# A change to a kernel

A Trainium2 kernel in raw Bass. Each change is traced through the code before it is run; then its result is given, and at the end why.

## The inputs

The reference program's inputs, by name, type and shape:

~~~text
L0_attn_a_x: float32 [2, 1024, 128]
L0_attn_a_wq: float32 [128, 1024]
L0_attn_a_wk: float32 [128, 256]
L0_attn_a_wv: float32 [128, 256]
L0_attn_a_wo: float32 [1024, 128]
L0_attn_b_W_qkv: float32 [128, 3072]
L0_attn_b_W_out: float32 [1024, 128]
L0_ffn_wqkv: float32 [2, 128, 1536]
L0_ffn_q_scale: float32 [2, 64]
L0_ffn_k_scale: float32 [2, 64]
L0_ffn_wo: float32 [2, 512, 128]
L0_ffn_ln_g: float32 [2, 128]
L0_ffn_ln_b: float32 [2, 128]
L0_ffn_w1: float32 [2, 128, 682]
L0_ffn_b1: float32 [2, 682]
L0_ffn_w2: float32 [2, 341, 128]
L0_ffn_b2: float32 [2, 128]
L1_attn_a_w_qkv: float32 [128, 384]
L1_attn_a_b_qkv: float32 [384]
L1_attn_a_w_proj: float32 [128, 128]
L1_attn_a_b_proj: float32 [128]
L1_attn_b_ln1_g: float32 [128]
L1_attn_b_ln1_b: float32 [128]
L1_attn_b_Wqkv: float32 [128, 384]
L1_attn_b_bqkv: float32 [384]
L1_attn_b_Wo: float32 [128, 128]
L1_attn_b_bo: float32 [128]
L1_attn_b_ln2_g: float32 [128]
L1_attn_b_ln2_b: float32 [128]
L1_attn_b_W1: float32 [128, 512]
L1_attn_b_b1: float32 [512]
L1_attn_b_W2: float32 [512, 128]
L1_attn_b_b2: float32 [128]
L1_ffn_gate_w: bfloat16 [32, 128]
L1_ffn_bias: float32 [32]
L1_ffn_W1: bfloat16 [32, 128, 64]
L1_ffn_W3: bfloat16 [32, 128, 64]
L1_ffn_W2: bfloat16 [32, 64, 128]
L1_ffn_sw1: bfloat16 [64, 128]
L1_ffn_sw3: bfloat16 [64, 128]
L1_ffn_sw2: bfloat16 [128, 64]
L2_attn_a_Wq: float32 [128, 128]
L2_attn_a_bq: float32 [128]
L2_attn_a_Wk: float32 [128, 128]
L2_attn_a_bk: float32 [128]
L2_attn_a_Wv: float32 [128, 128]
L2_attn_a_bv: float32 [128]
L2_attn_b_Wq: float32 [128, 128]
L2_attn_b_bq: float32 [128]
L2_attn_b_Wk: float32 [128, 128]
L2_attn_b_bk: float32 [128]
L2_attn_b_Wv: float32 [128, 128]
L2_attn_b_bv: float32 [128]
L2_attn_b_Wo: float32 [128, 128]
L2_attn_b_bo: float32 [128]
L2_ffn_W1: float32 [512, 128]
L2_ffn_b1: float32 [512]
L2_ffn_W2: float32 [128, 512]
L2_ffn_b2: float32 [128]
L2_ffn_scale: float32 []
L3_attn_a_k: float32 [1, 512, 128]
L3_attn_a_v: float32 [1, 512, 128]
L3_attn_a_scale_factor: float32 [1]
L3_attn_a_dropout_p: float32 [1]
L3_attn_b_W_dq: float32 [64, 128]
L3_attn_b_W_uq: float32 [128, 64]
L3_attn_b_W_dkv: float32 [64, 128]
L3_attn_b_W_uk: float32 [128, 64]
L3_attn_b_W_uv: float32 [128, 64]
L3_attn_b_W_o: float32 [128, 128]
L3_ffn_q_node_w: float32 [15, 128]
L3_ffn_q_node_b: float32 [15]
L3_ffn_q_w1: float32 [16, 128, 64]
L3_ffn_q_b1: float32 [16, 64]
L3_ffn_q_w2: float32 [16, 64, 128]
L3_ffn_q_b2: float32 [16, 128]
L3_ffn_k_node_w: float32 [15, 128]
L3_ffn_k_node_b: float32 [15]
L3_ffn_k_w1: float32 [16, 128, 64]
L3_ffn_k_b1: float32 [16, 64]
L3_ffn_k_w2: float32 [16, 64, 128]
L3_ffn_k_b2: float32 [16, 128]
L3_ffn_v_node_w: float32 [15, 128]
L3_ffn_v_node_b: float32 [15]
L3_ffn_v_w1: float32 [16, 128, 64]
L3_ffn_v_b1: float32 [16, 64]
L3_ffn_v_w2: float32 [16, 64, 128]
L3_ffn_v_b2: float32 [16, 128]
~~~

## The kernel

This version passes the check below. Parts that the changes do not touch are left out, as marked.

~~~python
from contextlib import ExitStack, contextmanager
import numpy as np
import concourse.bass as bass
from concourse import mybir
F32 = mybir.dt.float32
BF16 = mybir.dt.bfloat16
ALU = mybir.AluOpType
ACT = mybir.ActivationFunctionType
AX_X = mybir.AxisListType.X
P = 128
S = 1024
NT = S // P
HALF = 512
NH = S // HALF
# ... lines 15 to 18 left out
class Core:
    def __init__(self, nc, ctx, dram):
        self.nc, self.ctx, self.dram = nc, ctx, dram
        self.sems = {}
        def sb(name, shape, dt=F32):
            return ctx.enter_context(nc.sbuf_tensor(name, shape, dt))
        self.sb = sb
        self.X = sb("residual", [P, NT, P])
        self.Y = sb("normalised", [P, NT, P])
        self.H = sb("shifted", [P, NT, P])
        self.XT = sb("x_t", [P, S])
        self.QT, self.KT = sb("q_t", [P, S]), sb("k_t", [P, S])
        self.QB, self.KB = sb("q_t_bf16", [P, S], BF16), sb("k_t_bf16", [P, S], BF16)
# ... lines 32 to 42 stand in the diff
        self.HT = sb("hidden_t", [P, 4, S])
        self.rest = self.HT[:, 0:2, :]
        self.top = self.HT[:, 2, :].bitcast(BF16).rearrange("p (n s) -> p n s", n=2)
# ... lines 46 to 52 stand in the diff
        self.W1E, self.W2E = sb("w_up_eff", [P, 4, P]), sb("w_down_eff", [P, 4, P])
        self.WB = sb("w_bf16", [P, 3, P], BF16)
        self.SEL = sb("pick_rows", [GATE_ROWS, P])
        self.gcols = sb("gain_bias", [P, 4])
        self.gates = sb("gates", [P, NT, GATE_ROWS])
# ... lines 58 to 63 left out
        self.probs = sb("probs_t", [P, 3, HALF])
        self.negmax = sb("neg_max", [P, 2, 4], BF16)
        self.negmax_row = sb("neg_max_row", [P, 2, HALF], BF16)
        self.rden = sb("rden", [P, 4, 1])
        self.odd = sb("odd_scaled", [P, 9])
        self.ident, self.identb = sb("ident", [P, P]), sb("ident_bf16", [P, P], BF16)
        self.masks = sb("masks", [P, 6, P], BF16)
        self.before = sb("before", [P, P])
        self.block1 = sb("block_ones", [P, P])
        self.pick8 = sb("pick8", [P, 8, P])
        self.ones = sb("ones", [P, HALF])
        self.first = sb("first_rows", [P, 3, P], BF16)
        self.rep = sb("replicate", [P, 4, P])
        self.coef = sb("piece_coefs", [P, 4])
        self.rope64 = sb("rope64", [P, 2, S])
        self.rope8 = sb("rope8", [P, 2, S])
        self.xpos = sb("xpos", [P, 4, S])
        self.PS = ctx.enter_context(nc.psum_tensor("psum", [P, 8, HALF], F32))
    def banks(self, first, n=2):
        return self.PS[:, first:first + n, :].rearrange("p b n -> p (b n)")
    def tiles(self, first):
        return self.banks(first).rearrange("p (t d) -> p t d", d=P)
    @contextmanager
    def stage(self, *names):
# ... lines 88 to 96 left out
def one(ap, i):
    v = ap[bass.ds(i, 1)]
    names = "abcd"[:len(v.shape) - 1]
    if len(names) == 1:
        return v
    return v.rearrange(f"z {' '.join(names)} -> (z {names[0]}) {' '.join(names[1:])}")
def load_constants(c):
# ... lines 104 to 110 stand in the diff
                sp.dma_start(dst[:], src).then_inc(loaded, 16)
            sp.dma_start(c.H[:, 0:6, :], d["c_masks"]).then_inc(loaded, 16)
            sp.dma_start(c.Y[:, 0:3, :], d["c_first"]).then_inc(loaded, 16)
            sp.dma_start(c.HT[96:100, :, :], d["c_onehot"]).then_inc(loaded, 16)
        @block.vector
        def _(dve):
            dve.memset(c.ones[:, :], 1.0).then_inc(const_set, 1)
            dve.memset(c.negmax_row[:, :, :], 0.0).then_inc(const_set, 1)
            dve.memset(c.carry[0][:, :], 0.0).then_inc(const_set, 1)
            dve.memset(c.carry[1][:, :], 0.0).then_inc(const_set, 1)
            dve.wait_ge(loaded, 16 * (len(todo) + 3))
            dve.tensor_copy(c.identb[:, :], c.ident[:, :]).then_inc(const_set, 1)
            dve.tensor_copy(c.masks[:, :, :], c.H[:, 0:6, :]).then_inc(const_set, 1)
            dve.tensor_copy(c.first[:, :, :], c.Y[:, 0:3, :]).then_inc(const_set, 1)
            dve.tensor_copy(c.KS[96:100, :, :], c.HT[96:100, :, :]).then_inc(const_set, 1)
def load_x(c, b):
    with c.stage("x_loaded") as (block, loaded):
        @block.sync
        def _(sp):
            sp.dma_start(c.X[:, :, :], one(c.dram["x"], b).rearrange("(t p) d -> p t d", p=P)).then_inc(loaded, 16)
            sp.wait_ge(loaded, 16)
def store_x(c, b):
    with c.stage("x_stored") as (block, stored):
        @block.sync
        def _(sp):
            sp.dma_start(one(c.dram["out"], b).rearrange("(t p) d -> p t d", p=P), c.X[:, :, :]).then_inc(stored, 16)
            sp.wait_ge(stored, 16)
def add_to(c, target, part):
    with c.stage("added") as (block, added):
        @block.vector
        def _(dve):
            dve.tensor_tensor(target[:, :, :], target[:, :, :], part, ALU.add).then_inc(added, 1)
# ... lines 143 to 145 left out
        def _(dve):
            dve.tensor_copy(c.H[:, :, 0:64], src[:, :, 0:64]).then_inc(done, 1)
            dve.memset(c.H[0:1, 0:1, 64:P], 0.0).then_inc(done, 1)
        @block.sync
        def _(sp):
            sp.dma_start(c.H[1:P, :, 64:P], src[0:P - 1, :, 64:P]).then_inc(moved, 16)
            sp.dma_start(c.H[0:1, 1:NT, 64:P], src[P - 1:P, 0:NT - 1, 64:P]).then_inc(moved, 16)
            sp.wait_ge(moved, 32)
def norm_and_turn(c, src, norm=None, gains=None, shift=False):
    with c.stage("ln_loaded", "ln_stats_done", "ln_aggr_done", "ln_root", "ln_rstd_done",
# ... lines 156 to 158 left out
        tiles = c.tiles(0)
        if gains is not None:
            @block.sync
            def _(sp):
                sp.dma_start(c.gcols[:, 0:2], gains).then_inc(loaded, 16)
# ... lines 164 to 180 left out
        def _(pe):
            for t in range(NT):
                if norm is not None:
                    pe.wait_ge(normed, t + 1)
                pe.transpose(tiles[:, t, :], src_t[:, t, :], c.ident[:, :]).then_inc(turned, 1)
        @block.scalar
        def _(act):
# ... lines 188 to 198 left out
            for h in range(NH):
                act.wait_ge(turned, (h + 1) * (NT // NH))
                part = c.XT[:, h * HALF:(h + 1) * HALF]
                if gains is None:
                    act.activation(part, c.banks(0)[:, h * HALF:(h + 1) * HALF], ACT.Copy).then_inc(out_done, 1)
                else:
                    act.activation(part, c.banks(0)[:, h * HALF:(h + 1) * HALF], ACT.Identity,
                                   bias=c.gcols[:, 1:2], scale=c.gcols[:, 0:1]).then_inc(out_done, 1)
class Heads:
    def __init__(self, dim, n, rows, scale, mode, keys=S):
        self.dim, self.n, self.rows, self.scale, self.mode = dim, n, rows, scale, mode
        self.key_tiles = keys // P
    def v(self, c, tile, h):
        w = self.dim + 1
        return c.VA[:, tile, h * w:(h + 1) * w]
    def sees(self, q):
        return {"full": (0, self.key_tiles), "causal": (0, q + 1), "window": (max(q - 1, 0), q + 1)}[self.mode]
    def mask(self, q, k, turned):
        if self.mode == "causal" and q == k:
            return int(turned)
        if self.mode == "window":
            return (2 if q == k else 4) + int(turned)
        return None
def clear_v(c, dim=64):
    with c.stage("ones_set") as (block, ones_set):
        @block.vector
        def _(dve):
            dve.memset(c.VA[:, :, :], 0.0 if dim == 8 else 1.0).then_inc(ones_set, 1)
            if dim == 8:
                dve.wait_ge(ones_set, 1)
                dve.memset(c.VA[:, :, 8:P:32], 1.0).then_inc(ones_set, 1)
def project(c, w, heads, bias=None, rope=None, xpos=None):
    turned = rope is not None or xpos is not None
    slots = 5 if turned else 3
    with c.stage("w_loaded", "projected", "rope_one", "rope_two", "rope_sum", "squared", "norm_summed",
                 "norm_root", "norm_clip", "norm_inv", "evacuated", "v_out", "b_loaded") as \
            (block, loaded, projected, one_done, two_done, summed, squared, norm_summed, norm_root,
             norm_clip, norm_inv, evacuated, v_out, b_loaded):
# ... lines 237 to 240 left out
        def v_to(h):
            at = h * (32 if heads.dim == 8 else heads.dim + 1)
# ... lines 243 to 246 left out
        def _(sp):
            sp.dma_start(c.W[:, 0:slots, :], w).then_inc(loaded, 16)
            if bias is not None:
                cols, row = bias
                sp.dma_start(c.bcols[:, 0:slots - 1], cols).then_inc(b_loaded, 16)
                sp.dma_start(c.vbias[:, :], row.partition_broadcast(P)).then_inc(b_loaded, 16)
        @block.tensor
        def _(pe):
            pe.wait_ge(loaded, 16)
            for s in range(slots - 1):
# ... lines 257 to 259 left out
                mm.then_inc(projected, 1)
# ... lines 261 to 271 left out
            tiles = c.tiles(0)
# ... lines 273 to 276 left out
        def _(dve):
            for n, (out, _) in enumerate(outs):
                dve.wait_ge(projected, step * (n + 1))
                straight = c.banks(2 * step * n)
# ... lines 281 to 288 left out
                across = c.banks(2 * step * n + 2)
# ... lines 290 to 345 left out
def attend(c, heads, out_at):
    units = [(h, half) for h in range(heads.n) for half in range(NH)]
    QPH = HALF // P
    pitch = P // heads.n
    work = []
    for u, (h, half) in enumerate(units):
# ... lines 352 to 356 left out
    first = [min(i for i, x in enumerate(work) if x[0] == u) for u in range(len(units))] + [len(work)]
    RING = QPH + 1
    first_index = {32: 0, 64: 1, 128: 2}[pitch]
    with c.stage("rows_ready", "rows_read", "scores_ready", "probs_ready", "pv_done",
# ... lines 361 to 454 left out
        def _(dve):
# ... lines 456 to 469 left out
            def divide(u):
                h, half = units[u]
# ... lines 472 to 497 left out
def project_out(c, target, w, bias=None):
    with c.stage("wo_loaded", "ctx_turned", "ctx_out", "y_ready", "y_added") as \
            (block, loaded, turned, ctx_out, y_ready, y_added):
        @block.sync
        def _(sp):
            sp.dma_start(c.WO[:, :], w).then_inc(loaded, 16)
            if bias is not None:
                sp.dma_start(c.vbias[:, :], bias.partition_broadcast(P)).then_inc(loaded, 16)
        @block.tensor
        def _(pe):
            for t in range(NT):
                pe.transpose(c.tiles(0)[:, t, :], c.CTX[:, t, :], c.ident[:, :]).then_inc(turned, 1)
            pe.wait_ge(loaded, 32 if bias is not None else 16)
            for t in range(NT):
                if t % (NT // NH) == 0:
                    pe.wait_ge(ctx_out, t // (NT // NH) + 1)
                pe.matmul(c.tiles(2)[:, t, :], c.CT[:, t * P:(t + 1) * P], c.WO[:, :],
                          start=True, stop=True).then_inc(y_ready, 1)
        @block.scalar
        def _(act):
            for h in range(NH):
                act.wait_ge(turned, (h + 1) * (NT // NH))
                act.activation(c.CT[:, h * HALF:(h + 1) * HALF], c.PS[:, h, :], ACT.Copy).then_inc(ctx_out, 1)
        @block.vector
        def _(dve):
            if bias is not None:
                dve.wait_ge(loaded, 32)
                dve.tensor_tensor(target[:, :, :], target[:, :, :], c.vbias[:, None, :].to_broadcast([P, NT, P]),
                                  ALU.add).then_inc(y_added, 1)
                dve.wait_ge(y_added, 1)
            for h in range(NH):
# ... lines 529 to 565 stand in the diff
        project(c, one(w, pair), heads, rope=rope, xpos=xpos)
        attend(c, heads, pair_out(c))
        project_out(c, target, one(wo, pair))
def attention8(c, w, bias, mode, rope=None):
    heads = Heads(8, 4, 32, 8.0 ** -0.5, mode)
    clear_v(c, 8)
    with c.nc.Fori(0, 4) as group:
        project(c, one(w, group), heads, bias=None if bias is None else (one(bias[0], group), bias[1][bass.ds(group, 1)].rearrange("z n -> (z n)")),
                rope=rope)
        attend_four(c, heads, group)
def attend_four(c, heads, group):
    QPH = HALF // P
    ROWS, TOP = 96, 100
    items = [(j, side) for j in range(4) for side in range(2)]
    sources = ((c.QT, c.QS), (c.KT, c.KS))
    uses = []
    for u in range(NH):
        for h in range(4):
            for j in range(QPH):
                lo, hi = heads.sees(u * QPH + j)
# ... lines 586 to 589 left out
    work = []
    for u in range(NH):
        for k in range(heads.key_tiles):
            cols = [j for j in range(QPH) if heads.sees(u * QPH + j)[0] <= k < heads.sees(u * QPH + j)[1]]
            if cols:
                work.append((u, k, cols[0], cols[-1] + 1))
    first = [min(i for i, x in enumerate(work) if x[0] == u) for u in range(NH)] + [len(work)]
    with c.stage("replicated", "top_done", "rest_done", "mid_done", "pieces_done", "rows_ready", "rows_read",
# ... lines 598 to 601 left out
        def item_banks(n):
            return 2 * (n % 3)
        @block.tensor
        def _(pe):
            def replicate(n):
                j, side = items[n]
# ... lines 608 to 613 left out
            def row_scores(i):
# ... lines 615 to 789 left out
def mlp(c, target, w1, b1, w2, b2, chunks, gated, batch_weights=False):
# ... lines 791 to 796 left out
        def _(sp):
            if not batch_weights:
                sp.dma_start(W1[:, 0:n_up, :], w1).then_inc(loaded, 16)
                sp.dma_start(W2[:, 0:chunks, :], w2).then_inc(loaded, 16)
            sp.dma_start(c.bcols[:, 0:n_up], b1).then_inc(b_loaded, 16)
            sp.dma_start(c.vbias[:, :], b2.partition_broadcast(P)).then_inc(b_loaded, 16)
# ... lines 803 to 843 left out
def experts(c, i, w, w2, sel, rows, bias=None, cast=False, add_tokens=None, add_turned=None):
# ... lines 845 to 859 left out
            def _(pool):
                pool.wait_ge(loaded, 48)
                pool.tensor_copy(c.W1[:, 0:2, :], c.WB[:, 0:2, :]).then_inc(cast_done, 1)
                pool.tensor_copy(c.W2[:, 0, :], c.WB[:, 2, :]).then_inc(cast_done, 1)
# ... lines 864 to 890 left out
        def _(act):
            for h in range(NH):
                act.wait_ge(up, h + 1)
                act.activation(c.HT[:, 1, h * HALF:(h + 1) * HALF], c.PS[:, 3 * h, :],
                               ACT.Silu if ups == 2 else ACT.Relu).then_inc(acted, 1)
# ... lines 896 to 920 left out
        def _(pe):
            for t in range(NT):
                pe.transpose(c.banks(0)[0:rows, t * P:(t + 1) * P], c.gates[:, t, 0:rows],
                             c.ident[:, :]).then_inc(turned, 1)
        @block.scalar
        def _(act):
            act.wait_ge(turned, NT)
            act.activation(c.gatesT[0:rows, :], c.banks(0)[0:rows, :], ACT.Copy).then_inc(out_done, 1)
# ... lines 929 to 936 left out
        def _(sp):
            sp.dma_start(c.WB[:, 0, 0:EXPERTS], d["moe_gate"]).then_inc(loaded, 16)
            sp.dma_start(c.ebias[:, :], d["moe_bias"].partition_broadcast(P)).then_inc(loaded, 16)
        @block.gpsimd
        def _(pool):
            pool.wait_ge(loaded, 32)
            pool.tensor_copy(c.W1[:, 0, 0:EXPERTS], c.WB[:, 0, 0:EXPERTS]).then_inc(cast_done, 1)
# ... lines 944 to 963 left out
        def _(act):
            act.wait_ge(logits, 1)
            act.activation(score, c.PS[:, 0, 0:NT * EXPERTS].rearrange("p (t e) -> p t e", e=EXPERTS),
                           ACT.Sigmoid).then_inc(sigm, 1)
# ... lines 968 to 1011 left out
        def _(sp):
            sp.dma_start(c.W1[:, 0, 0:LEAVES - 1], node_w).then_inc(loaded, 16)
            sp.dma_start(c.B1[:, 0, 0:LEAVES - 1], node_b).then_inc(loaded, 16)
# ... lines 1015 to 1047 left out
def leaf_bias(c, b2, turned=None, tokens=None):
    with c.stage("b2_loaded", "b2_done", "b2_out") as (block, loaded, done, out_done):
        @block.sync
        def _(sp):
            sp.dma_start(c.SEL[0:LEAVES, :], b2).then_inc(loaded, 16)
# ... lines 1053 to 1065 left out
        def _(act):
            act.wait_ge(done, 1)
            if turned is not None:
                act.activation(turned[:, :], c.banks(0), ACT.Copy).then_inc(out_done, 1)
            else:
                act.activation(tokens, c.tiles(0), ACT.Copy).then_inc(out_done, 1)
def shorten_q_k(c, keys=S):
    with c.stage("short_q", "short_k") as (block, short_q, short_k):
        @block.scalar
        def _(act):
            act.activation(c.QB[:, :], c.QT[:, :], ACT.Copy).then_inc(short_q, 1)
        @block.vector
        def _(dve):
            dve.tensor_copy(c.KB[:, 0:keys], c.KT[:, 0:keys]).then_inc(short_k, 1)
def whole_out(c):
    return lambda h, half: c.CTX[:, 4 * half:4 * half + 4, :]
def local_transformer(c):
    d = c.dram
    norm_and_turn(c, c.X, norm=c.Y)
    for layer in range(2):
        norm_and_turn(c, c.Y, shift=True)
        with c.stage("qk_scales") as (block, loaded):
            @block.sync
# ... lines 1089 to 1095 stand in the diff
    add_to(c, c.X, c.Y[:, :, :])
def mixture(c, n):
    d = c.dram
    norm_and_turn(c, c.X, norm=c.Y)
# ... lines 1100 to 1104 left out
    norm_and_turn(c, c.X, norm=c.Y)
    norm_and_turn(c, c.Y, norm=c.H, gains=d["l1b_ln1"])
    attention8(c, d["l1b_w"], (d["l1b_b"], d["l1b_bv"]), "causal", rope=c.rope8)
    project_out(c, c.Y, d["l1b_wo"], d["l1b_bo"])
    norm_and_turn(c, c.Y, norm=c.H, gains=d["l1b_ln2"])
    mlp(c, c.Y, d["l1b_w1"], d["l1b_b1"], d["l1b_w2"], d["l1b_b2"], 4, False)
    add_to(c, c.X, c.Y[:, :, :])
def adapted_mlp(c):
    d = c.dram
    norm_and_turn(c, c.X, norm=c.Y)
    with c.stage("lora_loaded", "lora_scaled", "lora_rows", "lora_sum") as (block, loaded, scaled, rows, summed):
        @block.sync
        def _(sp):
            sp.dma_start(c.W1[:, 0:4, :], d["l2f_w1"]).then_inc(loaded, 16)
            sp.dma_start(c.W2[:, :, :], d["l2f_w2"]).then_inc(loaded, 16)
            sp.dma_start(c.odd[:, 8:9], d["l2f_scale"].partition_broadcast(P)).then_inc(loaded, 16)
        @block.tensor
        def _(pe):
            for j in range(8):
                pe.matmul(c.tiles(0)[:, j, :], c.pick8[:, j, :], c.Y[:, 0, :], start=True, stop=True).then_inc(rows, 1)
# ... lines 1125 to 1141 left out
    heads = Heads(P, 1, P, P ** -0.5, "causal")
    norm_and_turn(c, c.X, norm=c.Y)
# ... lines 1144 to 1150 left out
    heads = Heads(P, 1, P, 1.0, "full", keys=keys)
    norm_and_turn(c, c.X, norm=c.Y)
# ... lines 1153 to 1155 left out
        def _(sp):
            sp.dma_start(c.W1[:, 0:4, :], d["l3a_k"].rearrange("(t p) d -> p t d", p=P)).then_inc(loaded, 16)
            sp.dma_start(c.VA[:, 0:4, 0:P], d["l3a_v"].rearrange("(t p) d -> p t d", p=P)).then_inc(v_in, 16)
            sp.wait_ge(v_in, 16)
        @block.vector
        def _(dve):
            dve.wait_ge(loaded, 16)
            for t in range(4):
                dve.tensor_scalar(c.W1E[:, t, :], c.W1[:, t, :], c.XT[:, 256 * t:256 * t + 1], None,
                                  ALU.mult).then_inc(k_scaled, 1)
        @block.tensor
        def _(pe):
            for t in range(4):
                pe.wait_ge(k_scaled, t + 1)
                pe.transpose(c.PS[:, 0, t * P:(t + 1) * P], c.W1E[:, t, :], c.ident[:, :]).then_inc(turned, 1)
        @block.scalar
        def _(act):
            act.activation(c.QT[:, :], c.XT[:, :], ACT.Copy).then_inc(k_out, 1)
            act.wait_ge(turned, 4)
            act.activation(c.KT[:, 0:keys], c.PS[:, 0, :], ACT.Copy).then_inc(k_out, 1)
# ... lines 1176 to 1180 left out
    heads = Heads(P, 1, P, P ** -0.5, "full")
    norm_and_turn(c, c.X, norm=c.Y)
    clear_v(c)
    for name, turned in (("q", c.QT), ("k", c.KT), ("v", None)):
# ... lines 1185 to 1193 left out
def latent_attention(c):
    d = c.dram
    norm_and_turn(c, c.X, norm=c.Y)
    with c.stage("lat_loaded", "lat_mm", "lat_out", "lat_zero", "lat_stored") as (block, loaded, mm_done, out_done, zeroed, stored):
# ... lines 1198 to 1203 left out
        def _(sp):
            for dst, src in ((dq, "dq"), (uqT, "uqT"), (dkv, "dkv"), (uk, "uk"), (uv, "uv"), (woT, "woT")):
                sp.dma_start(dst, d[f"l3b_{src}"]).then_inc(loaded, 16)
            sp.wait_ge(out_done, 6)
            sp.dma_start(d["scratch_w"].rearrange("g p s n -> p g s n"), wide).then_inc(stored, 16)
            sp.wait_ge(stored, 16)
# ... lines 1210 to 1221 left out
        def _(dve):
            dve.memset(wide, 0.0).then_inc(zeroed, 1)
            dve.wait_ge(mm_done, 1)
            dve.tensor_copy(aT, c.PS[:, 0, 0:P]).then_inc(out_done, 1)
            dve.wait_ge(mm_done, 2)
            dve.tensor_copy(veT, c.PS[0:64, 1, 0:P]).then_inc(out_done, 1)
            dve.wait_ge(mm_done, 4)
            dve.tensor_copy(keT, c.PS[0:64, 3, 0:P]).then_inc(out_done, 1)
            dve.wait_ge(zeroed, 1)
            dve.wait_ge(mm_done, 6)
            for s, bank in enumerate((2, 4, 5)):
                for g in range(4):
                    ins = dve.tensor_copy(wide[:, g, s, :].rearrange("p (h w) -> p h w", w=32)[:, :, 0:8],
                                          c.PS[:, bank, 32 * g:32 * g + 32].rearrange("p (h e) -> p h e", e=8))
                ins.then_inc(out_done, 1)
    attention8(c, d["scratch_w"], None, "causal")
    add_to(c, c.X, c.CTX[:, :, :])
def network(nc, dram):
    with ExitStack() as ctx:
# ... lines 1241 to 1243 left out
        def gqa():
            norm_and_turn(c, c.X, norm=c.Y)
            attention64(c, c.X, d["l0a_w"], d["l0a_wo"], 8, "causal", 0.125, rope=c.rope64)
        def mha():
            norm_and_turn(c, c.X, norm=c.Y)
            clear_v(c)
# ... lines 1250 to 1263 stand in the diff
            project_out(c, c.X, d["l1a_wo"], d["l1a_bo"])
        def small_causal():
            norm_and_turn(c, c.X, norm=c.Y)
            attention8(c, d["l2b_w"], (d["l2b_b"], d["l2b_bv"]), "causal")
# ... lines 1268 to 1278 left out
def constants():
# ... lines 1280 to 1295 left out
    rep, coef = np.zeros((P, 4, P), f), np.zeros((P, 4), f)
    for a in range(3):
        for b in range(3):
            for n in range(8):
                row = 32 * a + 8 * b + n
                coef[row] = (a >= 1, a == 2, b >= 1, b == 2)
# ... lines 1302 to 1307 stand in the diff
        return (f(1) / np.power(f(10000), np.arange(0, dim, 2, dtype=f) / f(dim))).astype(f)
    fr = t[None, :] * frequencies(64)[:, None]
    cos, sin = np.cos(fr), np.sin(fr)
    out["c_rope64"] = np.stack([np.tile(cos, (4, 1)), np.concatenate([-sin, sin] * 2)], 1).astype(f)
    base = ((np.arange(0, 64, 2, dtype=f) + f(0.4 * 64)) / f(1.4 * 64)).astype(f)
    power = ((t - f(S // 2)) / f(32)).astype(f)
    scale = np.power(base[:, None], power[None, :]).astype(f)
    out["c_xpos"] = np.stack([np.tile(cos * scale, (4, 1)), np.concatenate([-sin * scale, sin * scale] * 2),
# ... lines 1316 to 1318 left out
    rope8 = np.zeros((4, 32, 2, S), f)
    rope8[:, 0:8, 0] = np.tile(np.cos(fr8), (2, 1))
    rope8[:, 0:8, 1] = np.concatenate([-np.sin(fr8), np.sin(fr8)])
    out["c_rope8"] = rope8.reshape(P, 2, S)
    for name, rows in (("c_sel34", GATE_ROWS), ("c_sel16", LEAVES)):
# ... lines 1324 to 1328 left out
    return out
def swap_halves(w, dim):
    lead = w.shape[:-1]
    v = w.reshape(*lead, -1, 2, dim // 2)
# ... lines 1333 to 1338 stand in the diff
    for s, w in enumerate(parts):
        out[:, :, s, :, 0:8] = w.reshape(rows, 4, 4, 8).transpose(1, 0, 2, 3)
    return out.reshape(4, rows, len(parts), P)
def by_chunks(w, n):
    return np.ascontiguousarray(w.reshape(n, P, w.shape[-1]).transpose(1, 0, 2))
def layouts(a):
    d = {"x": a["L0_attn_a_x"]}
    def small_biases(name, q_k, v):
        d[name] = by_fours([b.reshape(1, P) for b in q_k])[:, 0].transpose(0, 2, 1)
        d[name + "v"] = by_fours([v.reshape(1, P)])[:, 0, 0]
# ... lines 1349 to 1358 stand in the diff
    for n in range(2):
        w = a["L0_ffn_wqkv"][n]
        q, k, v = w[:, 0:512], w[:, 512:1024], w[:, 1024:]
        stacks["w"].append(by_pairs([q, swap_halves(q, 64), k, swap_halves(k, 64), v], 4))
        stacks["wo"].append(a["L0_ffn_wo"][n].reshape(4, P, P))
        qs, ks = a["L0_ffn_q_scale"][n], a["L0_ffn_k_scale"][n]
        stacks["scales"].append(np.stack([np.tile(s, 2) for s in (qs, swap_halves(qs, 64), ks, swap_halves(ks, 64))], 1))
# ... lines 1366 to 1376 left out
    for name, parts in stacks.items():
# ... lines 1378 to 1438 left out
~~~

## The check

Each version is built for the chip and then run in the instruction-level simulator with its race detector on. The run must end, and the outputs must be finite and agree with the reference within bounds. A version can fail by a data race, a semaphore race, a deadlock, NaN or inf, wrong values, a read of memory that it has not written, or a refusal by the build. The simulator fills memory that was never written with NaN and refuses most reads of bytes that still belong to an earlier tile.

## Change 1, to the kernel above

~~~diff
--- before.py
+++ after.py
@@ -32,11 +32,14 @@
         self.T1, self.T2 = sb("turned", [P, S]), sb("squares", [P, S])
         self.VA = sb("v_and_ones", [P, NT, 136])
         self.QS, self.KS = sb("q_pieces", [P, 4, S], BF16), sb("k_pieces", [P, 4, S], BF16)
+        self.K3 = sb("k_third", [P, 2, S], BF16)
+        self.coef64 = sb("piece_coefs64", [P, 3])
         self.probs8 = sb("probs8_t", [P, 3, 4, HALF])
         self.rowmax = sb("row_max", [P, 2, 4, 4, 2])
         self.negmax8 = sb("neg_max8", [P, 2, 4, 4], BF16)
         self.out8 = sb("out8_t", [P, 2, HALF])
         self.rden8 = sb("rden8", [P, 2, 4, 4])
+        self.wrows = self.probs8[:, 0, :, :].rearrange("p a (m n) -> p (a m) n", n=P)
         self.vbias = sb("v_bias", [P, P])
         self.bcols = sb("bias_columns", [P, 6])
         self.CTX, self.CT = sb("context", [P, NT, P]), sb("context_t", [P, S])
@@ -46,7 +49,7 @@
         self.mid = self.HT[:, 3, :].bitcast(BF16).rearrange("p (n s) -> p n s", n=2)
         self.stats, self.mv = sb("ln_stats", [P, NT, 6]), sb("ln_mean_var", [P, NT, 2])
         self.rstd = sb("ln_rstd", [P, NT, 2])
-        self.W, self.B = sb("w_qkv", [P, 5, P]), sb("b_qkv", [1, 5, P])
+        self.W = sb("w_qkv", [P, 9, P])
         self.WO, self.BO = sb("w_out", [P, P]), sb("b_out", [1, P])
         self.W1, self.B1 = sb("w_up", [P, 6, P]), sb("b_up", [1, 6, P])
         self.W2, self.B2 = sb("w_down", [P, 4, P]), sb("b_down", [1, P])
@@ -104,7 +107,7 @@
     d = c.dram
     with c.stage("const_loaded", "const_set") as (block, loaded, const_set):
         todo = [(c.ident, d["c_ident"]), (c.before, d["c_before"]), (c.block1, d["c_block1"]),
-                (c.pick8, d["c_pick8"]), (c.rep, d["c_rep"]), (c.coef, d["c_coef"]), (c.rope64, d["c_rope64"]), (c.rope8, d["c_rope8"]), (c.xpos, d["c_xpos"])]
+                (c.pick8, d["c_pick8"]), (c.rep, d["c_rep"]), (c.coef, d["c_coef"]), (c.coef64, d["c_coef64"]), (c.rope64, d["c_rope64"]), (c.rope8, d["c_rope8"]), (c.xpos, d["c_xpos"])]
         @block.sync
         def _(sp):
             for dst, src in todo:
@@ -529,37 +532,313 @@
                 dve.wait_ge(y_ready, (h + 1) * (NT // NH))
                 t = slice(h * (NT // NH), (h + 1) * (NT // NH))
                 dve.tensor_tensor(target[:, t, :], target[:, t, :], c.tiles(2)[:, t, :], ALU.add).then_inc(y_added, 1)
-def project_rows_out(c, pair):
-    per_row = 1024 // 64
-    w = c.HT[:, 0:2, :].rearrange("p a (m n) -> p (a m) n", n=P)
-    by_place = c.CT[:, :].rearrange("p (m r) -> p r m", m=per_row)
-    with c.stage("ctx_turned", "ctx_out", "y_ready", "y_added") as (block, turned, ctx_out, y_ready, y_added):
+def attend_pair(c, pair, w, mode, scale, rope=None, xpos=None, target=None, wo=None):
+    heads = Heads(64, 2, 64, scale, mode)
+    turned = rope is not None or xpos is not None
+    per_item = 2 if turned else 1
+    items = [(h, side) for h in range(2) for side in range(2)]
+    ring = 2 if turned else 4
+    slots = 4 * per_item + 1
+    QPH = HALF // P
+    units = [(half, h) for half in range(NH) for h in range(2)]
+    USES = QPH + 1
+    work = []
+    for u, (half, h) in enumerate(units):
+        for k in range(heads.key_tiles):
+            cols = [j for j in range(QPH) if heads.sees(half * QPH + j)[0] <= k < heads.sees(half * QPH + j)[1]]
+            if cols:
+                work.append((u, k, cols[0], cols[-1] + 1))
+    first = [min(i for i, x in enumerate(work) if x[0] == u) for u in range(len(units))] + [len(work)]
+    rows_mode = target is None
+    pieces = ((c.QS[:, 0:2, :], c.QS[:, 2:4, :]), (c.KS[:, 0:2, :], c.KS[:, 2:4, :], c.K3))
+    PER_ROW = 1024 // 64
+    row_w = c.wrows
+    by_place = c.CT[:, :].rearrange("p (m r) -> p r m", m=PER_ROW)
+    def item_banks(n):
+        return 2 * per_item * (n % ring)
+    v_banks = item_banks(4)
+    with c.stage("w_loaded", "projected", "turn_one", "turn_two", "turn_sum", "top_done", "rest_done", "piece2_done",
+                 "pieces_done", "v_out", "rows_ready", "rows_read", "scores_ready", "probs_ready", "pv_done",
+                 "rden_done", "out_done", "ctx_turned", "ctx_out", "y_ready", "y_added", "wo_loaded",
+                 "nat_ready", "nat_square", "nat_sum", "norm_step", "norm_root", "norm_turned", "norm_rows",
+                 "norm_wide") as \
+            (block, w_loaded, projected, turn_one, turn_two, turn_sum, top_done, rest_done, piece2_done,
+             pieces_done, v_out, rows_ready, rows_read, scores_ready, probs_ready, pv_done,
+             rden_done, out_done, ctx_turned, ctx_out, y_ready, y_added, wo_loaded,
+             nat_ready, nat_square, nat_sum, norm_step, norm_root, norm_turned, norm_rows, norm_wide):
+        @block.sync
+        def _(sp):
+            sp.dma_start(c.W[:, 0:slots, :], one(w, pair)).then_inc(w_loaded, 16)
+            if not rows_mode:
+                sp.dma_start(c.WO[:, :], one(wo, pair)).then_inc(wo_loaded, 16)
         @block.tensor
         def _(pe):
-            for t in range(NT):
-                pe.transpose(c.tiles(0)[:, t, :], c.CTX[:, t, :], c.ident[:, :]).then_inc(turned, 1)
-            pe.wait_ge(ctx_out, NH)
-            for h in range(2):
-                on = slice(64 * h, 64 * h + 64)
-                for m in range(per_row):
-                    mm = pe.matmul(c.PS[on, 2, 0:P], c.CT[on, 64 * m:64 * m + 64], w[on, m, :],
-                                   start=m == 0, stop=m == per_row - 1)
+            def item(n):
+                if n >= ring:
+                    pe.wait_ge(rest_done, n - ring + 1)
+                for s in range(per_item):
+                    for h in range(NH):
+                        mm = pe.matmul(c.PS[:, item_banks(n) + 2 * s + h, :], c.W[:, per_item * n + s, :],
+                                       c.XT[:, h * HALF:(h + 1) * HALF], start=True, stop=True)
+                mm.then_inc(projected, 1)
+            def values():
+                pe.wait_ge(rest_done, 5 - ring)
+                for t in range(NT):
+                    mm = pe.matmul(c.tiles(v_banks)[:, t, :], c.XT[:, t * P:(t + 1) * P], c.W[:, slots - 1, :],
+                                   start=True, stop=True)
+                mm.then_inc(projected, 1)
+            def row_scores(u, j):
+                half, h = units[u]
+                q = half * QPH + j
+                use = u * USES + j
+                lo, hi = heads.sees(q)
+                if use >= 2:
+                    pe.wait_ge(rows_read, use - 1)
+                k = lo
+                while k < hi:
+                    n = 1
+                    masked = heads.mask(q, k, False)
+                    while (masked is None and k + n < hi and (k + n - lo) % QPH and
+                           heads.mask(q, k + n, False) is None):
+                        n += 1
+                    col = (k - lo) % QPH * P
+                    out = c.PS[:, 2 * (use % 2) + (k - lo) // QPH, col:col + n * P]
+                    mm = pe.matmul(out, pieces[0][0][:, h, q * P:(q + 1) * P], pieces[1][0][:, h, k * P:(k + n) * P],
+                                   start=True, stop=masked is None)
+                    if masked is not None:
+                        mm = pe.matmul(out, c.identb[:, :], c.masks[:, masked, :], start=False, stop=True)
+                    k += n
+                mm.then_inc(rows_ready, 1)
+            def max_row(u):
+                use = u * USES + QPH
+                pe.wait_ge(rows_read, use)
+                for j in range(QPH):
+                    mm = pe.matmul(c.PS[0:1, 2 * (use % 2), j * P:(j + 1) * P], c.negmax[:, u % 2, j:j + 1],
+                                   c.identb[:, :], start=True, stop=True)
+                mm.then_inc(rows_ready, 1)
+            def scores(n):
+                u, k, lo, hi = work[n]
+                half, h = units[u]
+                if n >= 2:
+                    pe.wait_ge(probs_ready, n - 1)
+                if n == first[u]:
+                    pe.wait_ge(rows_read, (u + 1) * USES)
+                out = c.PS[:, 4 + n % 2, lo * P:hi * P]
+                q0 = half * HALF
+                for i, (qp, kp) in enumerate(((0, 0), (1, 1), (0, 2))):
+                    pe.matmul(out, pieces[1][kp][:, h, k * P:(k + 1) * P],
+                              pieces[0][qp][:, h, q0 + lo * P:q0 + hi * P], start=i == 0, stop=False)
+                for j in range(lo, hi):
+                    masked = heads.mask(half * QPH + j, k, True)
+                    if masked is not None:
+                        pe.matmul(c.PS[:, 4 + n % 2, j * P:(j + 1) * P], c.identb[:, :], c.masks[:, masked, :],
+                                  start=False, stop=False)
+                mm = pe.matmul(out, c.first[:, 2, :], c.negmax_row[:, u % 2, lo * P:hi * P], start=False, stop=True)
+                mm.then_inc(scores_ready, 1)
+            def weighted(n):
+                u, k, lo, hi = work[n]
+                half, h = units[u]
+                pe.wait_ge(probs_ready, n + 1)
+                if n == first[u] and u >= 1:
+                    pe.wait_ge(out_done, u)
+                for j in range(lo, hi):
+                    mm = pe.matmul(c.PS[:, 6, j * 65:(j + 1) * 65], c.probs[:, n % 3, j * P:(j + 1) * P],
+                                   heads.v(c, k, h), start=n == first[u] and j == lo,
+                                   stop=k + 1 == heads.sees(half * QPH + j)[1], skip_group_check=True)
+                mm.then_inc(pv_done, 1)
+            def turn_context(half):
+                pe.wait_ge(out_done, 2 * (half + 1))
+                if half:
+                    pe.wait_ge(y_added, half)
+                for j in range(QPH):
+                    mm = pe.transpose(c.PS[:, 7, j * P:(j + 1) * P], c.CTX[:, half * QPH + j, :], c.ident[:, :])
+                mm.then_inc(ctx_turned, 1)
+            def project_context(half):
+                pe.wait_ge(ctx_out, half + 1)
+                if rows_mode:
+                    n = 32
+                    for h in range(2):
+                        on = slice(64 * h, 64 * h + 64)
+                        at = 64 * h + n * half
+                        for m in range(PER_ROW):
+                            mm = pe.matmul(c.PS[at:at + n, 7, 0:P], c.CT[on, 64 * m + n * half:64 * m + n * half + n],
+                                           row_w[on, m, :], start=m == 0, stop=m == PER_ROW - 1)
+                        mm.then_inc(y_ready, 1)
+                    return
+                pe.wait_ge(wo_loaded, 16)
+                for j in range(QPH):
+                    t = half * QPH + j
+                    mm = pe.matmul(c.PS[:, 7, j * P:(j + 1) * P], c.CT[:, t * P:(t + 1) * P], c.WO[:, :],
+                                   start=True, stop=True)
                 mm.then_inc(y_ready, 1)
+            pe.wait_ge(w_loaded, 16)
+            for n in range(len(items)):
+                item(n)
+            values()
+            pe.wait_ge(v_out, 1)
+            pe.wait_ge(rest_done, 4)
+            pe.wait_ge(pieces_done, 4)
+            for j in range(QPH):
+                row_scores(0, j)
+            max_row(0)
+            for u in range(len(units)):
+                ahead = list(range(QPH)) if u + 1 < len(units) else []
+                for n in range(first[u], first[u + 1]):
+                    scores(n)
+                    if ahead and ((n - first[u]) % 2 == 1 or first[u + 1] - first[u] < 8):
+                        row_scores(u + 1, ahead.pop(0))
+                    if n > first[u]:
+                        weighted(n - 1)
+                    if u == 2 and n == first[u] + 1:
+                        turn_context(0)
+                    if u == 2 and n == first[u] + 3:
+                        project_context(0)
+                while ahead:
+                    row_scores(u + 1, ahead.pop(0))
+                if u + 1 < len(units):
+                    max_row(u + 1)
+                weighted(first[u + 1] - 1)
+            turn_context(1)
+            project_context(1)
         @block.scalar
         def _(act):
-            rows = S // per_row // NH
-            for h in range(NH):
-                act.wait_ge(turned, (h + 1) * (NT // NH))
-                act.activation(by_place[:, h * rows:(h + 1) * rows, :],
-                               c.PS[:, h, :].rearrange("p (r m) -> p r m", m=per_row), ACT.Copy).then_inc(ctx_out, 1)
+            def source(n):
+                return c.rest[:, n % 2, :] if turned else c.banks(item_banks(n))
+            def top(n):
+                h, side = items[n]
+                act.wait_ge(turn_sum if turned else projected, n + 1)
+                if side == 0:
+                    if n >= 2:
+                        act.wait_ge(rest_done, n - 1)
+                    act.activation(c.top[:, 0, :], source(n), ACT.Copy, scale=c.coef64[:, 0:1]).then_inc(top_done, 1)
+                else:
+                    act.activation(pieces[1][0][:, h, :], source(n), ACT.Copy).then_inc(top_done, 1)
+            def second(n):
+                h, side = items[n]
+                act.wait_ge(rest_done, n + 1)
+                dst = pieces[0][0] if side == 0 else pieces[1][1]
+                act.activation(dst[:, h, :], c.rest[:, n % 2, :], ACT.Copy).then_inc(piece2_done, 1)
+            for n in range(len(items) + 1):
+                if n < len(items):
+                    top(n)
+                if n:
+                    second(n - 1)
+            act.wait_ge(projected, 5)
+            act.activation(c.VA[:, :, 0:130].rearrange("p t (h w) -> p t h w", h=2)[:, :, :, 0:64],
+                           c.tiles(v_banks).rearrange("p t (h w) -> p t h w", h=2), ACT.Copy).then_inc(v_out, 1)
+            def context_out(half):
+                act.wait_ge(ctx_turned, half + 1)
+                if rows_mode:
+                    act.activation(by_place[:, 32 * half:32 * half + 32, :],
+                                   c.PS[:, 7, :].rearrange("p (r m) -> p r m", m=PER_ROW), ACT.Copy).then_inc(ctx_out, 1)
+                else:
+                    act.activation(c.CT[:, half * HALF:(half + 1) * HALF], c.PS[:, 7, :], ACT.Copy).then_inc(ctx_out, 1)
+            for n, (u, k, lo, hi) in enumerate(work):
+                act.wait_ge(scores_ready, n + 1)
+                if n >= 3:
+                    act.wait_ge(pv_done, n - 2)
+                act.activation(c.probs[:, n % 3, lo * P:hi * P], c.PS[:, 4 + n % 2, lo * P:hi * P], ACT.Exp,
+                               scale=scale).then_inc(probs_ready, 1)
+                if u == 2 and n == first[u] + 2:
+                    context_out(0)
+            context_out(1)
         @block.vector
         def _(dve):
-            dve.wait_ge(y_ready, 2)
-            tile = c.X[:, bass.ds(pair, 1), :].rearrange("p z d -> p (z d)")
-            dve.tensor_tensor(tile, tile, c.PS[:, 2, 0:P], ALU.add).then_inc(y_added, 1)
+            def turn(n):
+                x = c.rest[:, n % 2, :]
+                side = items[n][1]
+                straight, across = c.banks(item_banks(n)), c.banks(item_banks(n) + 2)
+                dve.wait_ge(projected, n + 1)
+                if n >= 2:
+                    dve.wait_ge(pieces_done, n - 1)
+                if xpos is None:
+                    dve.tensor_tensor(x, straight, rope[:, 0, :], ALU.mult).then_inc(turn_one, 1)
+                    dve.tensor_tensor(c.T1[:, :], across, rope[:, 1, :], ALU.mult).then_inc(turn_two, 1)
+                dve.wait_ge(turn_one, n + 1)
+                dve.wait_ge(turn_two, n + 1)
+                dve.tensor_tensor(x, x, c.T1[:, :], ALU.add).then_inc(turn_sum, 1)
+            def rest(n):
+                h, side = items[n]
+                x = c.rest[:, n % 2, :]
+                source = x if turned else c.banks(item_banks(n))
+                dve.wait_ge(top_done, n + 1)
+                if n >= 2:
+                    dve.wait_ge(pieces_done, n - 1)
+                if side == 0:
+                    dve.tensor_tensor(x, source, c.top[:, 0, :], ALU.subtract).then_inc(rest_done, 1)
+                else:
+                    dve.scalar_tensor_tensor(x, pieces[1][0][:, h, :], c.coef64[:, 2:3], source,
+                                             ALU.mult, ALU.add).then_inc(rest_done, 1)
+            def third(n):
+                h, side = items[n]
+                x = c.rest[:, n % 2, :]
+                dve.wait_ge(piece2_done, n + 1)
+                if side == 0:
+                    dve.scalar_tensor_tensor(pieces[0][1][:, h, :], pieces[0][0][:, h, :], c.coef64[:, 1:2], x,
+                                             ALU.mult, ALU.add).then_inc(pieces_done, 1)
+                else:
+                    dve.tensor_tensor(pieces[1][2][:, h, :], x, pieces[1][1][:, h, :],
+                                      ALU.subtract).then_inc(pieces_done, 1)
+            for n in range(len(items) + 1):
+                if turned and n < len(items):
+                    turn(n)
+                if n and turned:
+                    third(n - 1)
+                if n < len(items):
+                    rest(n)
+                if n and not turned:
+                    third(n - 1)
+            def maxima(u):
+                half, h = units[u]
+                for j in range(QPH):
+                    use = u * USES + j
+                    lo, hi = heads.sees(half * QPH + j)
+                    dve.wait_ge(rows_ready, use + 1)
+                    dve.tensor_reduce(c.negmax[:, u % 2, j:j + 1], c.banks(2 * (use % 2))[:, 0:(hi - lo) * P],
+                                      AX_X, ALU.max, negate=True).then_inc(rows_read, 1)
+                use = u * USES + QPH
+                dve.wait_ge(rows_ready, use + 1)
+                if u >= 2:
+                    dve.wait_ge(scores_ready, first[u - 1])
+                dve.tensor_copy(c.negmax_row[0:1, u % 2, :], c.PS[0:1, 2 * (use % 2), :]).then_inc(rows_read, 1)
+            def divide(u):
+                half, h = units[u]
+                dve.wait_ge(pv_done, first[u + 1])
+                if u:
+                    dve.wait_ge(out_done, u)
+                o = c.PS[:, 6, 0:QPH * 65].rearrange("p (q w) -> p q w", w=65)
+                dve.reciprocal(c.rden[:, :, :], o[:, :, 64:65]).then_inc(rden_done, 1)
+                dve.wait_ge(rden_done, u + 1)
+                dve.tensor_tensor(c.CTX[:, half * QPH:(half + 1) * QPH, 64 * h:64 * h + 64], o[:, :, 0:64],
+                                  c.rden[:, :, :].to_broadcast([P, QPH, 64]), ALU.mult).then_inc(out_done, 1)
+            def add_out(half):
+                if rows_mode:
+                    dve.wait_ge(y_ready, 2 * (half + 1))
+                    for h in range(2):
+                        at = 64 * h + 32 * half
+                        tile = c.X[at:at + 32, bass.ds(pair, 1), :].rearrange("p z d -> p (z d)")
+                        ins = dve.tensor_tensor(tile, tile, c.PS[at:at + 32, 7, 0:P], ALU.add)
+                    ins.then_inc(y_added, 1)
+                    return
+                dve.wait_ge(y_ready, half + 1)
+                part = target[:, half * QPH:(half + 1) * QPH, :]
+                dve.tensor_tensor(part, part, c.PS[:, 7, :].rearrange("p (t d) -> p t d", d=P), ALU.add
+                                  ).then_inc(y_added, 1)
+            maxima(0)
+            for u in range(len(units)):
+                if u + 1 < len(units):
+                    maxima(u + 1)
+                if u == 2:
+                    add_out(0)
+                divide(u)
+            add_out(1)
+def attention64(c, target, w, wo, n_pairs, mode, scale, rope=None, xpos=None):
+    clear_v(c)
+    with c.nc.Fori(0, n_pairs) as pair:
+        attend_pair(c, pair, w, mode, scale, rope=rope, xpos=xpos, target=target, wo=wo)
 def pair_out(c):
     return lambda h, half: c.CTX[:, 4 * half:4 * half + 4, 64 * h:64 * h + 64]
-def attention64(c, target, w, wo, n_pairs, mode, scale, rope=None, xpos=None):
+def attention64_old(c, target, w, wo, n_pairs, mode, scale, rope=None, xpos=None):
     heads = Heads(64, 2, 64, scale, mode)
     clear_v(c)
     with c.nc.Fori(0, n_pairs) as pair:
@@ -1089,7 +1368,7 @@
             def _(sp):
                 sp.dma_start(c.gcols[:, :], d["l0f_scales"][layer]).then_inc(loaded, 16)
                 sp.wait_ge(loaded, 16)
-        attention64(c, c.Y, d["l0f_w"][layer], d["l0f_wo"][layer], 4, "window", 8.0, xpos=c.xpos)
+        attention64_old(c, c.Y, d["l0f_w"][layer], d["l0f_wo"][layer], 4, "window", 8.0, xpos=c.xpos)
         shift_tokens(c, c.Y)
         norm_and_turn(c, c.H, norm=c.CTX, gains=d["l0f_ln"][layer])
         mlp(c, c.Y, d["l0f_w1"][layer], d["l0f_b1"][layer], d["l0f_w2"][layer], d["l0f_b2"][layer], 3, True)
@@ -1250,14 +1529,10 @@
             with c.stage("wo_loaded") as (block, loaded):
                 @block.sync
                 def _(sp):
-                    w = c.HT[:, 0:2, :].rearrange("p a (m n) -> p (a m) n", n=P)
-                    sp.dma_start(w, d["l0b_wo"]).then_inc(loaded, 16)
+                    sp.dma_start(c.wrows, d["l0b_wo"]).then_inc(loaded, 16)
                     sp.wait_ge(loaded, 16)
-            heads = Heads(64, 2, 64, 0.125, "full")
             with nc.Fori(0, 8) as pair:
-                project(c, one(d["l0b_w"], pair), heads)
-                attend(c, heads, pair_out(c))
-                project_rows_out(c, pair)
+                attend_pair(c, pair, d["l0b_w"], "full", 0.125)
         def small_full():
             norm_and_turn(c, c.X, norm=c.Y)
             attention8(c, d["l1a_w"], (d["l1a_b"], d["l1a_bv"]), "full")
@@ -1302,6 +1577,7 @@
                 for j in range(4):
                     rep[32 * j + n, j, row] = 1
     out["c_rep"], out["c_coef"] = rep, coef
+    out["c_coef64"] = np.stack([i >= 64, -(i >= 64).astype(f), -(i < 64).astype(f)], 1).astype(f)
     out["c_onehot"] = np.ascontiguousarray(np.broadcast_to(np.eye(4, dtype=f)[:, :, None], (4, 4, S)))
     t = np.arange(S, dtype=f)
     def frequencies(dim):
@@ -1333,6 +1609,14 @@
     return v[..., ::-1, :].reshape(w.shape)
 def by_pairs(parts, n_pairs):
     return np.ascontiguousarray(np.stack([w.reshape(w.shape[0], n_pairs, P) for w in parts], 2).transpose(1, 0, 2, 3))
+def doubled_pairs(parts, v, n_pairs):
+    out = np.zeros((n_pairs, P, 2 * len(parts) + 1, P), v.dtype)
+    sides = out[:, :, 0:-1].reshape(n_pairs, P, 2, len(parts), 2, 64)
+    for s, w in enumerate(parts):
+        sides[:, :, :, s] = w.reshape(P, n_pairs, 2, 1, 64).transpose(1, 0, 2, 3, 4)
+    out[:, :, 0:-1] = sides.reshape(n_pairs, P, 2 * len(parts), P)
+    out[:, :, -1] = v.reshape(P, n_pairs, P).transpose(1, 0, 2)
+    return out
 def by_fours(parts):
     rows = parts[0].shape[0]
     out = np.zeros((4, rows, len(parts), 4, 32), parts[0].dtype)
@@ -1349,10 +1633,10 @@
     def doubled(w):
         return np.broadcast_to(w.reshape(P, 4, 1, 64), (P, 4, 4, 64)).reshape(P, 1024)
     q, k, v = a["L0_attn_a_wq"], doubled(a["L0_attn_a_wk"]), doubled(a["L0_attn_a_wv"])
-    d["l0a_w"] = by_pairs([q, swap_halves(q, 64), k, swap_halves(k, 64), v], 8)
+    d["l0a_w"] = doubled_pairs([q, swap_halves(q, 64), k, swap_halves(k, 64)], v, 8)
     d["l0a_wo"] = a["L0_attn_a_wo"].reshape(8, P, P)
     w = a["L0_attn_b_W_qkv"]
-    d["l0b_w"] = by_pairs([w[:, 0:1024], w[:, 1024:2048], w[:, 2048:]], 8)
+    d["l0b_w"] = doubled_pairs([w[:, 0:1024], w[:, 1024:2048]], w[:, 2048:], 8)
     d["l0b_wo"] = np.concatenate([a["L0_attn_b_W_out"].reshape(16, 64, P).transpose(1, 0, 2)] * 2)
     stacks = {"w": [], "wo": [], "scales": [], "ln": [], "w1": [], "b1": [], "w2": [], "b2": []}
     hid = a["L0_ffn_w2"].shape[1]
~~~

### Trace

1. The hunks in order.
- SBUF: adds `K3` [P,2,S] bf16, `coef64` [P,3], and `wrows`, a view of `probs8[:,0]`.
- `W` grows from 5 to 9 slots; `B` goes.
- `load_constants` gains one load in `todo`.
- `project_rows_out` goes. `attend_pair` comes: PSUM banks 0 to 7, 30 semaphore names, `QS`, `KS`, `K3`, `rest`, `top`, `T1`, `VA`, `CTX`, `CT`. `attention64` now calls it; the older form becomes `attention64_old`.
- The local transformer takes `attention64_old`.
- `mha` loads `wrows` and calls `attend_pair` eight times.
- Host: `c_coef64`, `doubled_pairs`, new layouts of `l0a_w` and `l0b_w`.

2. Space. `K3` adds 4096 B, `coef64` 12, `W` 2048, and `B` returns 2560: about 3.6 KB net. Lines 58 to 63 are left out, so no total can be formed. The printed buffers come to roughly 186 KiB against about 208 KiB usable in the Trainium skill's SBUF page, which leaves room. No printed line uses `c.B`.

3. Constants. `dve.wait_ge(loaded, 16 * (len(todo) + 3))` follows the longer list, so `coef64` is written before use. Its columns are [i>=64], -[i>=64], -[i<64]. The definition of `i` is left out.

4. Weight layout. `sides[:, :, :, s]` is (pairs, P, 2, 2, 64) and receives (pairs, P, 2, 1, 64), so each head fills both 64-column halves. The slot is parts*h + s. The kernel reads `per_item * n + s` with n = 2h + side: turned, h=1, side=1, s=1 is slot 7, which is kswap of head 1. Unturned n=3 is k of head 1. V is the last slot, 8 or 4. What `sides` holds is written back by `out[:, :, 0:-1] = ...`.

5. Do the pieces add up? For q, `top` is 0 below partition 64 and q1 above; `rest` is q below and q-q1 above. `QS[:,h]` becomes (q1; q2), and the third step gives (q1; q3). For k, `KS[:,h]` is (k1; k1); `rest` is (k-k1; k); the second piece is (k2; k1), and `K3` is (k3; k2). The pairs (0,0),(1,1),(0,2) give q1k1+q2k1, q1k2+q3k1, q1k3+q2k2. These are the six leading terms, each once.

6. Piece pipeline, turned. DVE runs turn0, rest0, turn1, third0, rest1, turn2, third1, rest2, turn3, third2, rest3, third3. ACT runs top0, top1, second0, top2, second1, top3, second2, second3. Does third0 wait on something behind it? It needs second0, which follows top1, which needs turn1; turn1 precedes third0. third1 needs second1 after top2 after turn2, also earlier. turn2 needs item 2, which waits `rest_done` 1. No cycle. Slot `rest[:,0]` is rewritten by turn2 after `pieces_done` 1, hence after second0 and third0. `top[:,0]` is rewritten by top2 after `rest_done` 1, and `T1` is rewritten only after the previous add, through top_done and turn_sum.

7. Unturned, DVE runs rest0, rest1, third0, rest2, third1, rest3, third2, third3. rest2 waits `pieces_done` 1, from third0 just before. Items 0 to 3 occupy banks 0-7, and `values()` overwrites banks 0-1 after `rest_done` 1; top0 precedes rest0. Turned, it waits for 3, so item 2 has left banks 0-3. PE then waits for v_out 1, rest_done 4 and pieces_done 4, so every bank and every piece is ready.

8. Operands. `scalar_tensor_tensor(x, pieces[1][0][:, h, :], c.coef64[:, 2:3], source, ...)` has at most one PSUM tensor and all starts at partition 0. The PSUM page's single-PSUM-input rule holds. The bf16 outputs go to SBUF.

9. Row maxima. Each unit has 5 uses. Use 6 writes bank 0 after `rows_read` 5, which is the copy of use 4 from bank 0. Use 12 waits for 11, the first reduce of maxima(2), which follows divide(0); that needs `pv_done` of unit 0 only. `max_row(0)` waits for 4, so all four negmax columns exist. `negmax_row` slot 0 is rewritten for unit 2 after `scores_ready` reaches first[1], so unit 0's scores have read it. Rows beyond 0 meet `c.first[:,2,:]`; its values are left out, and `first_index` gives 2 to a pitch of 128.

10. Scores and values. Causal work counts are 4,4,8,8. scores(n) writes bank 4+n%2 after `probs_ready` n-1. `probs` slot n%3 is rewritten after `pv_done` n-2. In bank 6 only the first matmul of a unit has `start`; the PSUM page says it clears the bank's bits, so later column groups overwrite and then add. The next unit's first weighted waits for `out_done` u, so divide has read bank 6.

11. Bank 7. At u=2 the PE runs turn_context(0) at first+1, and its wait for `out_done` 2 was already met by weighted(first). ACT runs context_out(0) after exp first+2. project_context(0) at first+3 waits for `ctx_out` 1; scores(first+3) was issued before it, so ACT is not starved. DVE runs maxima(3), add_out(0), divide(2). maxima(3) needs max_row(3) at the end of PE's unit 2, after project_context(0). turn_context(1) waits for `out_done` 4 and `y_added` 1. Both units have 8 items, so the trigger indices exist. No cycle and no collision.

12. Rows mode. `CT` column 64m+r holds token 16r+m; half 1 fills r=32..63 and the matmul takes `64 * m + n * half`. Outputs land at 64h+32half, matching X rows. With K=64, M=32 the starts are 0, 32, 64, 96, which the TensorE page allows. Two row tiles in one bank use different quadrants, and the page on PSUM reports collisions per bank × quadrant. Its vendor warning about row tiles of one bank is broader; but that quote concerns simultaneous access, and measured pairs on different quadrants run clean only for different engines. This stays a small risk.

13. `y_ready` rises twice per half and add_out waits for 2 or 4. Only the last of two adds increments `y_added`. VectorE is strict FIFO in the PSUM page, so the first add has started earlier; its reads of bank 7 end before the second's completion.

14. `wrows` is written by the load in `mha` and waited for there. `rest` and `top` lie in `HT`, so the move avoids overwriting the weights. `probs8` is not written within `attend_pair`.

15. V: `VA` columns 64 and 129 keep the ones from `clear_v`; `v_out` fills the rest. The unused names `nat_*` and `norm_*` cost semaphores; the stage's allocation is left out.

16. Weighing: no certain fault was found. The riskiest new access is bank 7 shared by transposes, outputs and adds during unit 2, closed by `pe.wait_ge(y_added, half)` and the `ctx_out` wait. What remains is left-out code (semaphore supply, `i`, space) and the 64×32 array tiles. The forecast is a pass.

Verdict before the run: it passes the check (chance of passing: 77 in 100).

### Result

The version produced NaN or inf.

~~~text
NonfiniteError: dt.float32@psum_set:[[4096, 128], [1, 1024]]_acted has 3 nonfinite elements, 0.002288818359375%
~~~

## Trying a fix

The message reports 3 nonfinite values in an activation over 128 partitions by 1024 columns of `psum`; likely an Exp of the eight-wide attention, whose lines are left out. `load_constants` copies `c_onehot` once into `c.KS[96:100, :, :]`. `attend_four` has `ROWS, TOP = 96, 100`, so those rows likely apply the negated row maximum to the scores. In `attend_pair`, `pieces[1][0][:, h, :]` and `pieces[1][1][:, h, :]` cover all of `KS` on all 128 partitions, so key pieces replace the one-hot rows. Later scores then carry a wrong maximum and Exp can overflow. The new `pieces = ...` line set this off. The rows must be one-hot again before every `attention8`. Restoring them there costs no SBUF, unlike a second `KS`, and serves every caller, whatever ran before.

~~~diff
--- before.py
+++ after.py
@@ -849,4 +849,12 @@
     heads = Heads(8, 4, 32, 8.0 ** -0.5, mode)
     clear_v(c, 8)
+    with c.stage("const_loaded", "const_set") as (block, loaded, const_set):
+        @block.sync
+        def _(sp):
+            sp.dma_start(c.HT[96:100, :, :], c.dram["c_onehot"]).then_inc(loaded, 16)
+        @block.vector
+        def _(dve):
+            dve.wait_ge(loaded, 16)
+            dve.tensor_copy(c.KS[96:100, :, :], c.HT[96:100, :, :]).then_inc(const_set, 1)
     with c.nc.Fori(0, 4) as group:
         project(c, one(w, group), heads, bias=None if bias is None else (one(bias[0], group), bias[1][bass.ds(group, 1)].rearrange("z n -> (z n)")),
~~~

Each `attention8` now starts with `KS[96:100]` one-hot, by the same load and copy that `load_constants` uses, and the wait for 16 covers the load. `HT` should be free there, since its weights and hidden values belong to finished stages. The stage names are old ones, so no semaphore is likely added. What remains is left-out code: a stage that may not allow these names again, a live value in `HT`, or a second fault later in the network. Chance of passing: 86 in 100.

The patched version passed the check.

The run confirms that `KS[96:100]` was the fault, since restoring those rows alone let the version pass; the patched version was not run on a chip. The patch cures it. It gives up one setting of the rows: each `attention8` adds a load and a copy, and the copy in `load_constants` stays, though no printed line needs it any longer. That an `Exp` of `attend_four` raised the message was a guess at left-out lines, and so is the use of these rows for the negated maximum. The rows could also be restored in `clear_v` for `dim == 8`.

## Why change 1 failed

The deciding rule is in the code: a constant set once lasts only while no stage overwrites it. Before the change, the printed writers of `q_t` and `k_t` left `KS` alone, and the eight-wide attention likely kept its own pieces below `ROWS`, so the rows set at the start survived. The overwrite is ordinary ordered dataflow, so a chip would compute with the same wrong rows (not run).

The trace in hindsight. No step visited the constant in `KS`. Step 1 listed `KS` among the buffers of `attend_pair`, and step 5 described the new contents of `KS[:,h]`. Neither asked what `KS` already held.

Step 3 followed only `coef64` through `load_constants`, although the copy into `KS` is printed there. Step 14 made the right inquiry for `wrows`, `rest` and `top`, and did not make it for the piece buffers. `sources = ((c.QT, c.QS), (c.KT, c.KS))` names the later user, and in the failing version `attention8` calls only `clear_v(c, 8)` before its loop.

Step 16 called bank 7 the riskiest access, though the new full-partition write to `KS` was riskier. The small risk of step 12, two row tiles in one bank, is unchanged in the patched version. That pass does not settle it for a chip.

To carry over. When a change makes a stage write a buffer that other stages also use, list every value that earlier code leaves there for a later reader, such as constants set once in the setup code. Check that each is still intact, or set again, before that reader.
